# A change to a kernel

A Trainium2 kernel in raw Bass for eight cores. Each change is traced through the code before it is run; then its result is given, and at the end why.

## The inputs

The reference program's inputs, by name, type and shape, before any split over the cores:

~~~text
L0_attn_x: float32 [8, 512, 128]
L0_attn_w_qkv: float32 [384, 128]
L0_attn_w_proj: float32 [128, 128]
L0_attn_b_proj: float32 [128]
L0_ffn_Wr: float32 [128, 8]
L0_ffn_br: float32 [8]
L0_ffn_W1: float32 [8, 128, 128]
L0_ffn_b1: float32 [8, 128]
L0_ffn_W2: float32 [8, 128, 128]
L0_ffn_b2: float32 [8, 128]
L1_attn_Wq: float32 [128, 128]
L1_attn_bq: float32 [128]
L1_attn_Wk: float32 [128, 128]
L1_attn_bk: float32 [128]
L1_attn_Wv: float32 [128, 128]
L1_attn_bv: float32 [128]
L1_attn_Wo: float32 [128, 128]
L1_attn_bo: float32 [128]
L1_ffn_w_gate: float32 [352, 128]
L1_ffn_w_up: float32 [352, 128]
L1_ffn_w_down: float32 [128, 352]
~~~

## The kernel

This version passes the check below. Parts that the changes do not touch are left out, as marked.

~~~python
from contextlib import ExitStack
import concourse.bass as bass
from concourse import mybir
CORES = 8
P = 128
T, D = 512, 128
NT = T // P
H, DH = 16, 8
HG = 4
G = H // HG
E = 8
CAP = CORES * T // E
I = 352
IP = 384
IC = IP // P
BLOCK = 16
U = H * NT
LAG = 26
PVLAG = 2
HALF = T // 2
PAIR = 2
S_RING, RING = 2, 3
P_RING = 4
ROWS = 64
HP = H // 2
QPART = (0, 0, 0, 1, 1, 2)
KPART = (0, 1, 2, 0, 1, 0)
ROW_ORDER = (0, 1, 3, 4, 5, 2)
FIRST_ROW_ORDER = (0, 3, 5, 1, 4, 2)
NEG = len(QPART)
ROW_LOADS = NEG + 1
SQUARE = 32
EPS = 1e-5
BIG = -3.0e38
F32, BF16 = mybir.dt.float32, mybir.dt.bfloat16
I32, U32 = mybir.dt.int32, mybir.dt.uint32
ALU = mybir.AluOpType
ACT = mybir.ActivationFunctionType
X = mybir.AxisListType.X
OWN, LAST = 0, CORES
UNITS = range(CORES + 1)
START = [n * U for n in range(CORES)] + [(CORES + 3) * U]
ATTENTION = [(at + 16 * g, (kind, g)) for g in range(G) for at, kind in (
    (15, "negsplit"), (19, "neg"), (44, "o"), (46, "osum"), (48, "oscale"))] + [(98, ("oback",)), (100, ("proj",))]
PREPARE = [
    (-72, ("load",)), (-60, ("stats", 0)), (-58, ("ln", 0)), (-52, ("xT", 0)), (-48, ("q",)), (-45, ("qsplit",)),
    (-43, ("k",)), (-40, ("ksplit",)), (-24, ("v",)), (-18, ("xb",)),
] + [(-33 + 7 * g, ("rows", g)) for g in range(G)]
ROUTE = [(102, ("stats", 2)), (104, ("ln", 2)), (113, ("xT", 2)), (117, ("logits",)), (119, ("top",)),
         (121, ("argmax",)), (123, ("tally",))]
EXPERTS = [(122, ("gate",)), (124, ("maskT",)), (124, ("xg",)), (128, ("xgT",))]
EXPERTS += [(U * (2 + e // 4) + (6, 26, 43, 57)[e % 4], ("h", e)) for e in range(E)]
YSTEP = (U * 4 + 6, U * 4 + 43, (LAST - 1) * U + 101, (LAST - 1) * U + 101)
EXPERTS += [(YSTEP[t], ("y", t)) for t in range(NT)]
EXPERTS += [(YSTEP[t] + (13 if t > 1 else 1), ("gated", t)) for t in range(NT)]
PREPARE_LAST = [
    (-60, ("count",)), (-59, ("x2",)), (-43, ("stats", 1)), (-42, ("ln", 1)), (-38, ("xT", 1)), (-36, ("k",)),
    (-35, ("q",)), (-34, ("qsplit",)), (-34, ("ksplit",)), (-31, ("v",)), (-30, ("xb",)),
] + [(-33, ("rows", g)) for g in range(G)]
GATED = [
    (107, ("stats", 3)), (108, ("ln", 3)), (109, ("xmax",)), (110, ("fqx",)), (111, ("fmx",)), (120, ("xqT",)),
    (122, ("silu", 0)), (122, ("up", 0)), (123, ("silu", 1)), (123, ("up", 1)), (124, ("hid", 0)), (125, ("hid", 1)),
    (126, ("hmax", 0)), (127, ("silu", 2)), (127, ("up", 2)), (128, ("hscale", 0)), (129, ("silu", 3)),
    (129, ("up", 3)), (130, ("hrec", 0)), (131, ("hid", 2)), (132, ("hlow", 0)), (133, ("fqh", 0)), (134, ("hid", 3)),
    (135, ("hmax", 1)), (136, ("hmagic", 0)), (137, ("fmh", 0)), (138, ("hscale", 1)), (139, ("hrec", 1)),
    (140, ("hlow", 1)), (141, ("fqh", 1)), (142, ("hmagic", 1)), (143, ("fmh", 1)), (144, ("hqT", 0)),
    (145, ("hqT", 1)), (147, ("hqT", 2)), (148, ("hqT", 3)), (149, ("down", 0)), (150, ("down", 1)),
]
WEIGHTS = [(65, ("wscale",)), (67, ("wval",)), (78, ("wmagic",)), (80, ("wround",)), (103, ("wT", 0)), (118, ("wT", 1)),
           (122, ("wT", 2))]
LATER = [(22, ("loads", 0)), (38, ("loads", 1)), (U + 6, ("biases", 0)), (2 * U + 6, ("biases", 1)),
         (3 * U + 6, ("biases", 2)), (4 * U + 6, ("biases", 3)), (5 * U + 6, ("raw",)), (5 * U + 40, ("place",))]
WARM = {
    OWN: [(-57, ("warm", 14, "consts")), (-23, ("warm", 30, "v"))],
    LAST - 1: [(99, ("warm", 5, "turned")), (112, ("warm", 4, "rstd2")), (114, ("warm", 3, "xn2")),
               (118, ("warm", 5, "logits"))],
    LAST: [(-59, ("warm", 7, "count")), (-43, ("warm", 5, "stats1")), (-39, ("warm", 4, "rstd1")),
           (99, ("warm", 5, "turned")), (107, ("warm", 5, "summed")), (108, ("warm", 5, "var3")),
           (108, ("warm", 5, "rstd3")), (111, ("warm", 5, "xrec")), (112, ("warm", 7, "xm")), (121, ("warm", 3, "xq")),
           (130, ("warm", 5, "hamax0")), (133, ("warm", 5, "hrec0")), (135, ("warm", 5, "hamax1")),
           (140, ("warm", 5, "hrec1")), (141, ("warm", 5, "hv1")), (143, ("warm", 5, "hm1"))],
}
def pieces_of(unit):
    if unit == OWN + 1:
        return sorted([(-START[unit] - 32, ("load",))] + ATTENTION + PREPARE[1:] + ROUTE, key=lambda s: s[0])
    return (ATTENTION + (PREPARE_LAST + GATED if unit == LAST else PREPARE + ROUTE)
            + (EXPERTS + LATER if unit == OWN else []) + (WEIGHTS if unit == LAST - 1 else []) + WARM.get(unit, []))
SCHEDULE = sorted(((START[unit] + at, piece, unit) for unit in UNITS for at, piece in pieces_of(unit)),
                  key=lambda s: s[0])
STEPS = range(SCHEDULE[0][0], SCHEDULE[-1][0] + 1)
AT_STEP = {step: [] for step in STEPS}
for _at, _piece, _unit in SCHEDULE:
    AT_STEP[_at].append((_piece, _unit))
FILLING = ("neg", "proj", "xT", "q", "k", "v", "logits", "count", "maskT", "xgT", "h", "y", "xqT",
           "silu", "up", "hqT", "down", "wT")
BANKS = RING + S_RING * PAIR
def tile_at(step, lag):
    for unit in UNITS:
        if 0 <= step - lag - START[unit] < U:
            return unit, step - lag - START[unit]
    return None
def banks():
    of, turn, wide = {}, 0, 0
    for step in STEPS:
        at = tile_at(step, LAG)
        if at and at[1] % PAIR == 0:
            for n in range(PAIR):
                of[("turned", at[1] + n), at[0]] = turn % RING
                turn += 1
        for piece, unit in AT_STEP[step]:
            if piece[0] in FILLING:
                if tile_at(step, 0):
                    of[piece, unit] = turn % RING
                    turn += 1
                elif tile_at(step, LAG):
                    of[piece, unit] = RING + wide % (BANKS - RING)
                    wide += 1
                else:
                    of[piece, unit] = wide % BANKS
                    wide += 1
    return of
BANK = banks()
SOURCE = {("h", 0): ("xgT",), ("y", 0): ("h", E - 1), ("silu", 0): ("xqT",), ("down", 0): ("hqT", 1),
          ("down", 1): ("hqT", NT - 1), ("logits",): ("xT", 2)}
XN_READER, _last = {}, None
for _, _piece, _unit in SCHEDULE:
    if _piece[0] == "ln" and _last:
        XN_READER[_piece, _unit] = _last
    if _piece[0] == "xT":
        _last = _piece, _unit
def layer_of(unit):
    return int(unit == LAST)
def columns_at(step):
    found = []
    for half in range(2):
        at = tile_at(step, LAG + PVLAG + 2 * half)
        if at and at[1] % HG == HG - 1:
            whole = tile_at(step - 2 * half, 0) is not None
            if not (whole and half):
                found.append((at[0], at[1] // HG, slice(HALF * half, T if whole else HALF * (half + 1))))
    return found
def pair_place(unit, u):
    return (unit * U + u) // PAIR % S_RING
def vector_does(step, piece, unit):
    return (tile_at(step, 0) is None and (step > 0 or unit == OWN)
            and (piece, unit) not in ((("ksplit",), LAST), (("fqh", 0), LAST), (("fmh", 0), LAST)))
def scalar_rounds(step, unit):
    return tile_at(step, 0) is None and (step > 0 or unit == OWN)
def ordinals():
    n, of = {}, {}
    def event(kind, *key):
        of[(kind,) + key] = n.get(kind, 0)
        n[kind] = n.get(kind, 0) + 1
    for step in STEPS:
        if at := tile_at(step, 0):
            if at[1] % PAIR == 0:
                event("pair", at[0], at[1] // PAIR)
        if (at := tile_at(step, LAG)) and at[1] % PAIR == 0:
            for u in range(at[1], at[1] + PAIR):
                event(("fill", BANK[("turned", u), at[0]]), ("turned", u), at[0])
        for unit, block, cols in columns_at(step):
            if cols.stop == T:
                event("block", unit, block)
        for piece, unit in AT_STEP[step]:
            if (piece, unit) in BANK:
                event(("fill", BANK[piece, unit]), piece, unit)
            event(("piece", piece), unit)
# ... lines 168 to 172 left out
ORDINAL = ordinals()
def upto(kind, *at):
    return ORDINAL[(kind,) + at] + 1
def times(piece, unit):
    return ORDINAL[("piece", piece), unit] + 1
def fills(piece, unit):
    return ORDINAL[("fill", BANK[piece, unit]), piece, unit] + 1
def two_layers(nc, x, wq0, wk0, wv0, wp0, bp0, wr, br, w1, b1, w2, b2,
               wq1, bq1, wk1, bk1, wv1, bv1, wo1, bo1, wg, wu, wd, earlier, out):
    with ExitStack() as ctx:
        def sb(name, shape, dt=F32):
            return ctx.enter_context(nc.sbuf_tensor(name, shape, dt))
        def sem(name):
            return ctx.enter_context(nc.semaphore(name))
# ... lines 187 to 189 left out
        before = sb("before", [P, P], BF16)
# ... lines 191 to 218 left out
        negmax = sb("negmax", [P, 2, U])
        negrest = sb("negrest", [P, 2, 2, NT])
        negparts = sb("negparts", [P, P], BF16)
        negparts_by_part = negparts[:, 0:HG * 3 * NT].rearrange("p (a h n t) -> p n a h t", a=2, h=2, n=3)
# ... lines 223 to 235 left out
        stats = sb("stats", [P, NT, 6])
# ... lines 237 to 262 left out
        xamax, xscale, xrec = (sb(f"x{n}", [P, NT * D // BLOCK]) for n in ("amax", "scale", "rec"))
# ... lines 264 to 267 left out
        hid, hqT = (hidden[:, at:at + n * w].rearrange("p (n w) -> p n w", n=n)
                    for at, n, w in ((0, NT, I), (NT * I, NT, IP)))
        hamax, hscale, hrec = (sb(f"h{n}", [P, NT, I // BLOCK]) for n in ("amax", "scale", "rec"))
        xv = hidden[:, 0:T].rearrange("p (t d) -> p t d", t=NT)
        xm = hm.rearrange("p n w -> p (n w)")[:, 0:T].rearrange("p (t d) -> p t d", t=NT)
        raw, wval, wmagic = (sb(name, [P, 3, IP])[:] for name in ("raw", "wval", "wmagic"))
        wgrid = wval
        def bank(name, *n):
            return ctx.enter_context(nc.psum_tensor(name, [P, *n, T], F32))
# ... lines 277 to 297 left out
        max_done = sem("max_done")
# ... lines 299 to 306 left out
        negparts_ready = sem("negparts_ready")
        neg_rows = [sem(f"neg_rows{n}") for n in range(HG)]
# ... lines 309 to 337 left out
        SCALE = (float(DH) ** -0.5, float(D) ** -0.5)
        N_FIRST, N_CONSTS = 3, 6
# ... lines 340 to 350 left out
        def rows_in(unit):
            return 16 * (ROW_LOADS * (unit // 2 + 1) - 1)
        def by_group(w, g):
            return w.rearrange("k (d g b a) -> k g a d b", g=G, b=2, a=2)[:, g]
        def norm_of(n, unit):
            return (x0, x2, x1_own if unit == OWN else x1, x3)[n]
        def bcast(m, n):
            return m.unsqueeze(len(m.shape)).to_broadcast(list(m.shape) + [n])
        def blocks(m, d):
            return m.rearrange("p t (b k) -> p t b k", k=BLOCK)
        def wait_copied(engine, piece, unit):
            engine.wait_ge(copied[BANK[piece, unit]], fills(piece, unit))
        def wait_filled(engine, piece, unit):
            engine.wait_ge(filled[BANK[piece, unit]], fills(piece, unit))
        def wait_bank_free(engine, piece, unit):
            if fills(piece, unit) > 1:
                engine.wait_ge(copied[BANK[piece, unit]], fills(piece, unit) - 1)
        def split_in_three(engine, op, part, src, rest, done, first=True):
            if first:
                op.tensor_tensor(part(0), src, one[:].to_broadcast(list(src.shape)), ALU.mult).then_inc(done, 1)
                engine.drain()
            op.tensor_tensor(rest, src, part(0), ALU.subtract)
            second_and_third(engine, op, part, rest, done)
        def second_and_third(engine, op, part, rest, done):
            engine.drain()
            op.tensor_scalar(part(1), rest, 1.0, 0.0, ALU.mult, ALU.add).then_inc(done, 1)
            engine.drain()
            op.tensor_tensor(part(2), rest, part(1), ALU.subtract).then_inc(done, 1)
        def round_to_grid(engine, op, val, magic):
            op.tensor_tensor(val, val, magic, ALU.add)
            engine.drain()
            op.tensor_tensor(val, val, magic, ALU.subtract)
            engine.drain()
        def elementwise(engine, op, step, piece, unit):
# ... lines 385 to 416 left out
            if kind == "xb":
# ... lines 418 to 421 left out
                if unit >= 2:
                    wait_copied(engine, ("proj",), unit - 2)
                layer = layer_of(unit)
                op.tensor_tensor(xb[unit % 2][:], norm_of(layer, unit)[:],
# ... lines 426 to 446 left out
            if kind == "fmh":
# ... lines 448 to 450 left out
                for t in range(ts.start, ts.stop):
                    op.tensor_tensor(blocks(hq[:, t:t + 1, 0:I], I), blocks(hid[:, t:t + 1, :], I),
                                     bcast(hscale[:, t:t + 1, :], BLOCK), ALU.mult).then_inc(hq_ready[piece[1]], 1)
        block = ctx.enter_context(nc.Block())
        @block.sync
        def _(sp):
            for step in STEPS:
                for piece, unit in AT_STEP[step]:
# ... lines 459 to 479 left out
                    if kind == "rows":
# ... lines 481 to 485 left out
                        if unit >= 2 and g == 0:
                            wait_filled(sp, ("turned", U - 1), unit - 2)
                        if at := tile_at(step, 0):
                            sp.wait_ge(max_done, upto("pair", at[0], at[1] // PAIR))
                        of_group = slice(2 * g, 2 * g + 2)
                        source = slice(32 * g, 32 * (g + 1))
                        for n in FIRST_ROW_ORDER if unit == OWN else ROW_ORDER:
                            sp.wait_ge(parts_ready[0], 3 * unit + QPART[n] + 1)
                            sp.wait_ge(parts_ready[1], 3 * unit + KPART[n] + 1)
                            q_and_k = slice(QPART[n], 3 + KPART[n] + 1, 3 + KPART[n] - QPART[n])
                            sp.dma_start(qkx[slot][n::8, of_group, :, :], parts[source, q_and_k, :])\
                              .then_inc(qk_rows[slot][g], 16)
                        if unit >= 2:
                            sp.dma_start(qkx[slot][NEG::8, of_group, 0, :], zeros[source, :])\
                              .then_inc(qk_rows[slot][g], 16)
                    if kind == "neg":
                        g = piece[1]
                        wait_copied(sp, piece, unit)
                        for a in range(2):
                            first = ROWS * a + NEG
                            for h in range(2):
                                at = 3 * NT * (2 * a + h)
                                sp.dma_start(qx[slot][first:first + 8 * 3:8, 2 * g + h, :],
                                             negT[at:at + 3 * NT, :]).then_inc(neg_rows[2 * a + h], 16)
            for a in range(2):
                wait_copied(sp, ("down", a), LAST)
                ts = slice(2 * a, 2 * a + 2)
                sp.dma_start(out.rearrange("(p t) d -> p t d", t=NT)[:, ts, :], y_out[:, ts, :]).then_inc(stored, 16)
            sp.wait_ge(stored, 2 * 16)
        @block.gpsimd
        def _(pool):
            gp = nc.gpsimd
            gp.memset(ident[:], 0.0)
            gp.memset(identb[:], 0.0)
            gp.memset(zeros[:], 0.0).then_inc(consts_ready, 1)
            pool.drain()
            for m in (ident, identb):
                gp.affine_select(out=m[:], in_=m[:], compare_op=ALU.not_equal, fill=1.0, base=0,
                                 pattern=[[-1, P]], channel_multiplier=1).then_inc(consts_ready, 1)
            def other_constants():
                for n in range(2):
                    gp.memset(vx[n][:], 0.0)
                    pool.drain()
                    gp.memset(vx[n][:, :, :, DH:DH + 1], 1.0).then_inc(rows_fixed, 1)
                gp.memset(upto_here[:], 1.0)
                gp.memset(before[:], 1.0)
                gp.memset(onesb[:], 1.0)
                gp.memset(elsewhere[:], 0.0)
                pool.drain()
                gp.affine_select(out=upto_here[:], in_=upto_here[:], compare_op=ALU.is_ge, fill=0.0, base=0,
                                 pattern=[[1, P]], channel_multiplier=-1).then_inc(consts_ready, 1)
                gp.affine_select(out=before[:], in_=before[:], compare_op=ALU.is_gt, fill=0.0, base=0,
                                 pattern=[[1, P]], channel_multiplier=-1).then_inc(consts_ready, 1)
                gp.affine_select(out=elsewhere[:], in_=elsewhere[:], compare_op=ALU.not_equal, fill=BIG, base=0,
                                 pattern=[[1, E], [0, P]], channel_multiplier=-1).then_inc(consts_ready, 1)
                gp.iota(iota8[:], pattern=[[0, NT], [1, E]], base=0, channel_multiplier=0).then_inc(iota_ready, 1)
                gp.memset(b2_sb[:], 0.0)
                gp.memset(chosenT[:], 0.0)
                gp.memset(otherT[:], 0.0)
                gp.memset(raw, 0.0)
                pool.drain()
                gp.memset(wval[:, 0, 0:1], 0.0).then_inc(raw_zeroed, 1)
            for step in STEPS:
                for piece, unit in AT_STEP[step]:
                    kind = piece[0]
                    if kind == "ln":
                        n = piece[1]
                        if (piece, unit) in XN_READER:
                            wait_copied(pool, *XN_READER[piece, unit])
                        pool.wait_ge(var_ready, upto("var", unit, n))
                        gp.tensor_scalar(var_eps[:, n, :], moments[:, n, :, 1], EPS, 0.0, ALU.add, ALU.add)
                        pool.drain()
                        gp.tensor_tensor(rstd[:, n, :], var_eps[:, n, :], power[:], ALU.pow)\
                          .then_inc(rstd_ready[n], 1)
                        if n == 3:
                            gp.memset(hq[:, :, I:IP], 0.0).then_inc(hq_padded, 1)
                        if (piece, unit) == (("ln", 0), 0):
                            other_constants()
                    if kind == "negsplit":
                        g = piece[1]
                        pool.wait_ge(max_done, upto("pair", unit, 8 * g + 7))
                        if upto("neg", unit, g) > 1:
                            for h in range(HG):
                                pool.wait_ge(neg_rows[h], 16 * (upto("neg", unit, g) - 1))
                        neg = negmax[:, unit % 2, 16 * g:16 * (g + 1)].rearrange("p (h t a) -> p a h t", a=2, h=2)
                        split_in_three(pool, gp, lambda n: negparts_by_part[:, n], neg, negrest[:], negparts_ready)
                    if kind == "place":
                        pool.wait_ge(weights_in[1], 16 * len(loads[1]))
                        for j in range(2):
                            for g in range(G):
                                last = gp.tensor_copy(wqk[1][j][:, 32 * g:32 * (g + 1)], by_group(wqk_in[1][j], g))
                        last.then_inc(placed[1], 1)
                    if kind == "wval":
                        pool.wait_ge(w_scaled, 1)
                        gp.tensor_tensor(blocks(wval, IP), blocks(raw, IP), bcast(wrec[:], BLOCK), ALU.mult)\
                          .then_inc(w_valued, 1)
                    if kind == "wround":
                        pool.wait_ge(w_magic, 1)
                        gp.tensor_tensor(wval, wval, wmagic, ALU.add)
                        pool.drain()
# ... lines 586 to 591 left out
        @block.scalar
        def _(act):
            sc = nc.scalar
            act.wait_ge(qkv_weights_in, 16 * len(qkv_loads))
            for j in range(2):
                for g in range(G):
                    last = sc.activation(wqk[0][j][:, 32 * g:32 * (g + 1)], by_group(wqk_in[0][j], g), ACT.Copy)
            last.then_inc(placed[0], 1)
            for step in STEPS:
                at = tile_at(step, LAG)
                if at and at[1] % PAIR == 0:
                    for unit, u in ((at[0], at[1] + n) for n in range(PAIR)):
                        b, hh = u // HG, u % HG
                        bank = BANK[("turned", u), unit]
                        wait_filled(act, ("turned", u), unit)
                        if hh == 0 and upto("block", unit, b) > P_RING:
                            act.wait_ge(block_done, upto("block", unit, b) - P_RING)
                        sc.activation(prob[:, b % P_RING, hh, :], ps_side[bank], ACT.Exp).then_inc(copied[bank], 1)
                for piece, unit in AT_STEP[step]:
                    kind, side = piece[0], BANK.get((piece, unit), 0)
                    ps, ps_copied = ps_side[side], copied[side]
                    if kind == "neg":
                        wait_filled(act, piece, unit)
                        if upto("neg", unit, piece[1]) > 1:
                            for h in range(HG):
                                act.wait_ge(neg_rows[h], 16 * (upto("neg", unit, piece[1]) - 1))
                        sc.activation(negT[:], ps[0:HG * 3 * NT, 0:P // 2].bitcast(BF16), ACT.Copy)\
                          .then_inc(ps_copied, 1)
                    if kind in ("xT", "xgT", "xqT"):
                        dst = xgT if kind == "xgT" else xT
                        wait_filled(act, piece, unit)
                        sc.activation(dst[:], ps[:], ACT.Copy).then_inc(ps_copied, 1)
                    if kind in ("q", "k"):
                        layer, j = layer_of(unit), "qk".index(kind)
                        wait_filled(act, piece, unit)
                        scale = SCALE[layer] if j == 0 else 1.0
                        if layer == 1 and j == 0:
                            act.wait_ge(bias_scaled, 1)
                        bias = 0.0 if layer == 0 else bq1s[:] if j == 0 else bqk1[:, 1:2]
                        if scalar_rounds(step, unit):
# ... lines 632 to 636 left out
                    if kind == "v" and unit != LAST:
                        if unit < 2:
                            act.wait_ge(rows_fixed, unit + 1)
                        wait_filled(act, piece, unit)
                        sc.activation(vx[unit % 2][:, :, :, 0:DH],
                                      ps[:].rearrange("p (t h j) -> p t h j", t=NT, j=DH), ACT.Copy)\
                          .then_inc(ps_copied, 1)
                    if kind == "gate":
                        act.wait_ge(shifted_ready, 1)
                        sc.activation(expl[:], shifted[:], ACT.Exp).then_inc(expl_ready, 1)
                    if kind == "h":
                        e = piece[1]
                        if e == 0:
                            act.wait_ge(weights_in[0], 16 * len(loads[0]))
                        wait_filled(act, piece, unit)
                        sc.activation(hT[:, e, :], ps[:], ACT.Relu, bias=b1_sb[:, e:e + 1]).then_inc(ps_copied, 1)
                    if kind == "maskT":
                        act.wait_ge(raw_zeroed, 1)
                        wait_filled(act, piece, unit)
                        sc.activation(chosenT[0:E, :], ps[0:E, :], ACT.Copy)
                        sc.activation(otherT[0:E, :], ps[0:E, :], ACT.Copy, bias=1.0, scale=-1.0)\
                          .then_inc(ps_copied, 1)
                    if kind == "silu":
                        wait_filled(act, piece, unit)
                        sc.activation(silu2[:, piece[1], :], ps[:, 0:I], ACT.Tanh, scale=0.5).then_inc(tanh_ready, 1)
                    if kind == "hqT":
                        wait_filled(act, piece, unit)
                        sc.activation(hqT[:, piece[1], :], ps[:, 0:IP], ACT.Copy).then_inc(ps_copied, 1)
                    if kind == "wT":
                        n = piece[1]
                        wait_filled(act, piece, unit)
                        dst = wgu_T[:, n, 0:I] if n < 2 else wd_T[:].rearrange("p c k -> p (c k)")
                        sc.activation(dst, ps[:, 0:dst.shape[1]], ACT.Copy).then_inc(ps_copied, 1)
        @block.tensor
        def _(pe):
            te = nc.tensor
            pe.wait_ge(consts_ready, N_FIRST)
            def wait_side_free(step, piece, unit):
                wait_bank_free(pe, piece, unit)
                if BANK[piece, unit] >= RING and unit > OWN:
                    done = upto("pair", unit if unit == LAST and step > START[LAST] else LAST - 1, U // PAIR - 1)
                    pe.wait_ge(max_done, done)
                source = ("xT", layer_of(unit)) if piece[0] in ("q", "k", "v") else SOURCE.get(piece)
                if source and BANK[source, unit] != BANK[piece, unit]:
                    wait_copied(pe, source, unit)
            def turn(ps, ps_filled, src):
                for t in range(NT):
                    last = te.transpose(ps[:, P * t:P * (t + 1)], src(t), ident[:])
                last.then_inc(ps_filled, 1)
            def keep_warm(n):
                for _ in range(n):
                    te.matmul(ps_pv[:], identb[:], zeros[:], start=True, stop=True)
            def event(name, unit):
                return {
                    "consts": (consts_ready, N_FIRST),
                    "turned": (pv_read, upto("o", unit, G - 1)),
                    "v": (qkv_weights_in, 16 * len(qkv_loads)), "xn2": (xn_ready[2], LAST),
                    "rstd1": (rstd_ready[1], 1), "rstd2": (rstd_ready[2], LAST), "rstd3": (rstd_ready[3], 1),
                    "stats1": (stats_ready, upto("var", LAST, 1)), "var3": (var_ready, upto("var", LAST, 3)),
                    "logits": (copied[BANK[("logits",), LAST - 1]], fills(("logits",), LAST - 1)),
                    "count": (copied[BANK[("count",), LAST]], fills(("count",), LAST)),
                    "summed": (copied[BANK[("proj",), LAST]], fills(("proj",), LAST)),
                    "xrec": (xrec_ready, 1), "xm": (xm_ready, 1), "xq": (xq_ready, 1),
                    "hamax0": (hamax_ready, 1), "hamax1": (hamax_ready, 2),
                    "hrec0": (hrec_ready, 1), "hrec1": (hrec_ready, 2), "hv1": (hv_ready, 2), "hm1": (hm_ready, 2),
                }[name]
            for step in STEPS:
                at = tile_at(step, 0)
                if at and at[1] % PAIR == 0:
                    unit, u = at
                    slot, h2, qt, place = unit % 2, u // PAIR // NT, u // PAIR % NT, pair_place(unit, u)
                    if u % (HG * NT) == 0:
                        pe.wait_ge(qk_rows[slot][u // (HG * NT)], rows_in(unit))
                    if u == 0:
                        if unit in (OWN, LAST):
                            for n in range(RING, BANKS):
# ... lines 713 to 715 left out
                                if fill:
                                    pe.wait_ge(copied[n], fill)
                    if upto("pair", unit, u // PAIR) > S_RING:
                        pe.wait_ge(max_done, upto("pair", unit, u // PAIR) - S_RING)
                    scores = [(ps_s[place][:, a, :], qx[slot][ROWS * a:ROWS * (a + 1), h2, P * qt:P * (qt + 1)],
                               kx[slot][ROWS * a:ROWS * (a + 1), h2, :]) for a in range(2)]
                    warm = 2 if unit == OWN and u < LAG else 0
                else:
                    scores, warm = [], 0
                at = tile_at(step, LAG)
                turned = at is not None and at[1] % PAIR == 0
                if turned:
                    unit, u = at
                    slot, g, kt, hh = unit % 2, u // 16, u // HG % NT, u % HG
                    h2 = 2 * g + hh // 2
                    if kt == 0:
                        for a in range(2):
                            pe.wait_ge(neg_rows[2 * a + hh // 2], 16 * upto("neg", unit, g))
                for a in range(2):
                    if turned:
                        bank, rows = BANK[("turned", u + a), unit], slice(ROWS * a, ROWS * (a + 1))
                        wait_bank_free(pe, ("turned", u + a), unit)
                        te.matmul(ps_side[bank], kx[slot][rows, h2, P * kt:P * (kt + 1)], qx[slot][rows, h2, :],
                                  start=True, stop=True).then_inc(filled[bank], 1)
                    if scores:
                        out, q, k = scores[1 - a]
                        last = te.matmul(out, q, k, start=True, stop=True)
                        if a:
                            last.then_inc(scores_ready, 1)
                keep_warm(warm)
                for unit, b, cols in columns_at(step):
                    g, kt = b // NT, b % NT
                    if cols.start == 0:
                        if b == 0:
                            wait_copied(pe, ("v",), unit)
                        if kt == 0 and upto("o", unit, g) > 1:
                            pe.wait_ge(pv_read, upto("o", unit, g) - 1)
                        wait_copied(pe, ("turned", HG * b + HG - 1), unit)
                    for hh in range(HG):
                        last = te.matmul(ps_pv[32 * hh:32 * (hh + 1), cols], vx[unit % 2][:, kt, HG * g + hh, :],
                                         prob[:, b % P_RING, hh, cols], start=(kt == cols.start == 0),
                                         stop=(kt == NT - 1 and cols.stop == T))
                    if cols.stop == T:
                        last.then_inc(block_done, 1)
                for piece, unit in AT_STEP[step]:
                    kind, side, layer = piece[0], BANK.get((piece, unit), 0), layer_of(unit)
                    ps, ps_filled = ps_side[side], filled[side]
                    if kind in FILLING:
                        wait_side_free(step, piece, unit)
                    if kind == "warm":
                        if unit > OWN:
                            wait_copied(pe, ("turned", U - 1), unit if step > START[unit] else unit - 1)
                        pe.wait_ge(*event(piece[2], unit))
                        keep_warm(piece[1])
                    if kind == "neg":
                        pe.wait_ge(negparts_ready, 3 * upto("neg", unit, piece[1]))
                        te.transpose(ps[:, 0:P // 2].bitcast(BF16),
                                     negparts[:], identb[:]).then_inc(ps_filled, 1)
                    if kind == "proj":
                        if unit == 0:
                            pe.wait_ge(weights_in[0], 16 * len(loads[0]))
                        pe.wait_ge(oT_ready, unit + 1)
                        for t in range(NT):
                            last = te.matmul(ps[:, P * t:P * (t + 1)], oT[:, P * t:P * (t + 1)], wo[layer][:],
                                             start=True, stop=True)
                        last.then_inc(ps_filled, 1)
                    if kind == "xT":
                        pe.wait_ge(xn_ready[piece[1]], times(piece, unit))
                        turn(ps, ps_filled, lambda t: xn[:, t, :])
                    if kind in ("q", "k"):
                        if unit in (OWN, LAST):
                            pe.wait_ge(placed[layer], 1)
                        te.matmul(ps[:], wqk[layer]["qk".index(kind)][:], xT[:], start=True, stop=True)\
                          .then_inc(ps_filled, 1)
                    if kind == "v":
                        if unit in (OWN, LAST):
                            pe.wait_ge(*((weights_in[1], 16 * len(loads[1])) if layer else
                                         (qkv_weights_in, 16 * len(qkv_loads))))
                        for t in range(NT):
# ... lines 795 to 802 left out
                    if kind == "count":
                        pe.wait_ge(tally_ready, 1)
                        for t in range(NT):
                            for of in range(NT):
# ... lines 807 to 812 left out
                    if kind == "maskT":
                        pe.wait_ge(mask_ready, 1)
                        pe.wait_ge(consts_ready, N_CONSTS)
                        for t in range(NT):
                            last = te.transpose(ps[0:E, P * t:P * (t + 1)], own_mask[:, t, :], ident[:])
                        last.then_inc(ps_filled, 1)
                    if kind == "xgT":
                        pe.wait_ge(xg_ready, 1)
                        turn(ps, ps_filled, lambda t: xg[:, t, :])
                    if kind == "h":
# ... lines 823 to 833 left out
                    if kind == "xqT":
                        pe.wait_ge(xq_ready, 1)
                        turn(ps, ps_filled, lambda t: xq[:, t, :])
                    if kind in ("silu", "up"):
# ... lines 838 to 840 left out
                    if kind == "hqT":
                        t = piece[1]
                        pe.wait_ge(hq_ready[t // 2], t % 2 + 1)
                        pe.wait_ge(hq_padded, 1)
                        for c in range(IC):
                            last = te.transpose(ps[:, P * c:P * (c + 1)], hq[:, t, P * c:P * (c + 1)], ident[:])
# ... lines 847 to 854 left out
                    if kind == "wT":
                        n = piece[1]
                        pe.wait_ge(w_ready, 1)
                        for c in range(IC):
                            rows = P if n == 2 else min(P, I - P * c)
# ... lines 860 to 863 left out
        def _(dve):
            ve = nc.vector
            def maxima(amax, src):
                return ve.tensor_reduce(amax, src, X, ALU.max, apply_absolute_value=True)
            def scale_of(scale, amax):
                return ve.tensor_scalar(scale, amax, 1.0 / 6.0, 1e-12, ALU.mult, ALU.max)
            def lowered(rec):
                return ve.tensor_scalar(rec, rec, 1.0 - 2.0 ** -24, None, ALU.mult)
            def scales(amax, scale, rec):
                dve.drain()
                scale_of(scale, amax)
                dve.drain()
                ve.reciprocal(rec, scale)
                dve.drain()
                return lowered(rec)
            def magic_of(magic, val):
                ve.tensor_scalar(magic.bitcast(U32), val.bitcast(U32), 0x7F800000, None, ALU.bitwise_and)
                dve.drain()
                return ve.tensor_scalar(magic, magic, 1.0, 1.5 * 2.0 ** 22, ALU.max, ALU.mult)
            def start_rows(slot):
                ve.memset(qx[slot].bitcast(U32), 0)
                ve.memset(kx[slot].bitcast(U32), 0x3F803F80).then_inc(ones_rows, 1)
            ve.memset(power[:], -0.5)
            ve.memset(one[:], 1.0)
            ve.memset(negparts[:], 0.0)
            ve.memset(tally[:], 0.0)
            for step in STEPS:
                at = tile_at(step, 0)
                if at and at[1] % PAIR == PAIR - 1:
                    unit, u = at
                    dve.wait_ge(scores_ready, upto("pair", unit, u // PAIR))
                    ve.tensor_reduce(negmax[:, unit % 2, u + 1 - PAIR:u + 1], ps_s[pair_place(unit, u)][:], X,
                                     ALU.max, negate=True).then_inc(max_done, 1)
# ... lines 897 to 1066 left out
def _by_place(w):
    return w.reshape(H, DH, -1).transpose(1, 0, 2).reshape(D, -1)
def _by_turned(w):
    return w.reshape(G, HG, DH, -1).transpose(1, 0, 2, 3).reshape(D, -1)
def kernel(L0_attn_x, L0_attn_w_qkv, L0_attn_w_proj, L0_attn_b_proj, L0_ffn_Wr, L0_ffn_br, L0_ffn_W1, L0_ffn_b1,
# ... lines 1072 to 1096 left out
    args = {name[3:]: nc.dram_tensor(name, array.shape, mybir.dt.from_np(array.dtype), kind="ExternalInput").ap()
            for name, array in maps[0].items()}
    args["out"] = nc.dram_tensor("out_0", (T, D), F32, kind="ExternalOutput").ap()
# ... lines 1100 to 1103 left out
~~~

## The check

Each version is built for the chip and then run in the instruction-level simulator with its race detector on. The run must end, and the outputs must be finite and agree with the reference within bounds. A version can fail by a data race, a semaphore race, a deadlock, NaN or inf, wrong values, a read of memory that it has not written, or a refusal by the build. The simulator fills memory that was never written with NaN and refuses most reads of bytes that still belong to an earlier tile. The race detector takes semaphore waits and drains, with what follows from them, as order. Queue order serves between TensorE's matmuls and transposes, except in the row-tile case below; on another engine it does not order a compute instruction's write after an earlier compute instruction's read, whatever the distance. It also counts as data races, when nothing orders them, two engines on one PSUM bank and 32-partition quadrant, reads included; two matmuls from different row tiles of one tiling mode into one bank and quadrant; and two Pool instructions in which different Q7 cores both read or both write the same 16 partitions, the cores being counted from each operand's start partition. A wait on an engine's compute instruction covers its earlier compute instructions. Most reads of SBUF or PSUM bytes last written under another tensor's name are refused, padding included.

## Change 1, to the kernel above

~~~diff
--- before.py
+++ after.py
@@ -17,6 +17,7 @@
 U = H * NT
 LAG = 26
 PVLAG = 2
+LAST_LAG, LAST_PVLAG = 16, 8
 HALF = T // 2
 PAIR = 2
 S_RING, RING = 2, 3
@@ -42,6 +43,9 @@
 START = [n * U for n in range(CORES)] + [(CORES + 3) * U]
 ATTENTION = [(at + 16 * g, (kind, g)) for g in range(G) for at, kind in (
     (15, "negsplit"), (19, "neg"), (44, "o"), (46, "osum"), (48, "oscale"))] + [(98, ("oback",)), (100, ("proj",))]
+ATTENTION_LAST = [(at + 8 * q, (kind, q)) for q in range(H // PAIR) for at, kind in ((7, "negsplit"), (11, "neg"))]
+ATTENTION_LAST += [(at + (16 * g if g < G - 1 else 42), (kind, g)) for g in range(G) for at, kind in (
+    (40, "o"), (42, "osum"), (44, "oscale"))] + [(88, ("oback",)), (90, ("proj",))]
 PREPARE = [
     (-72, ("load",)), (-60, ("stats", 0)), (-58, ("ln", 0)), (-52, ("xT", 0)), (-48, ("q",)), (-45, ("qsplit",)),
     (-43, ("k",)), (-40, ("ksplit",)), (-24, ("v",)), (-18, ("xb",)),
@@ -58,13 +62,13 @@
     (-35, ("q",)), (-34, ("qsplit",)), (-34, ("ksplit",)), (-31, ("v",)), (-30, ("xb",)),
 ] + [(-33, ("rows", g)) for g in range(G)]
 GATED = [
-    (107, ("stats", 3)), (108, ("ln", 3)), (109, ("xmax",)), (110, ("fqx",)), (111, ("fmx",)), (120, ("xqT",)),
-    (122, ("silu", 0)), (122, ("up", 0)), (123, ("silu", 1)), (123, ("up", 1)), (124, ("hid", 0)), (125, ("hid", 1)),
-    (126, ("hmax", 0)), (127, ("silu", 2)), (127, ("up", 2)), (128, ("hscale", 0)), (129, ("silu", 3)),
-    (129, ("up", 3)), (130, ("hrec", 0)), (131, ("hid", 2)), (132, ("hlow", 0)), (133, ("fqh", 0)), (134, ("hid", 3)),
-    (135, ("hmax", 1)), (136, ("hmagic", 0)), (137, ("fmh", 0)), (138, ("hscale", 1)), (139, ("hrec", 1)),
-    (140, ("hlow", 1)), (141, ("fqh", 1)), (142, ("hmagic", 1)), (143, ("fmh", 1)), (144, ("hqT", 0)),
-    (145, ("hqT", 1)), (147, ("hqT", 2)), (148, ("hqT", 3)), (149, ("down", 0)), (150, ("down", 1)),
+    (97, ("stats", 3)), (98, ("ln", 3)), (99, ("xmax",)), (100, ("fqx",)), (101, ("fmx",)), (110, ("xqT",)),
+    (112, ("silu", 0)), (112, ("up", 0)), (113, ("silu", 1)), (113, ("up", 1)), (114, ("hid", 0)), (115, ("hid", 1)),
+    (116, ("hmax", 0)), (117, ("silu", 2)), (117, ("up", 2)), (118, ("hscale", 0)), (119, ("silu", 3)),
+    (119, ("up", 3)), (120, ("hrec", 0)), (121, ("hid", 2)), (122, ("hlow", 0)), (123, ("fqh", 0)), (124, ("hid", 3)),
+    (125, ("hmax", 1)), (126, ("hmagic", 0)), (127, ("fmh", 0)), (128, ("hscale", 1)), (129, ("hrec", 1)),
+    (130, ("hlow", 1)), (131, ("fqh", 1)), (132, ("hmagic", 1)), (133, ("fmh", 1)), (134, ("hqT", 0)),
+    (135, ("hqT", 1)), (137, ("hqT", 2)), (138, ("hqT", 3)), (139, ("down", 0)), (140, ("down", 1)),
 ]
 WEIGHTS = [(65, ("wscale",)), (67, ("wval",)), (78, ("wmagic",)), (80, ("wround",)), (103, ("wT", 0)), (118, ("wT", 1)),
            (122, ("wT", 2))]
@@ -75,15 +79,15 @@
     LAST - 1: [(99, ("warm", 5, "turned")), (112, ("warm", 4, "rstd2")), (114, ("warm", 3, "xn2")),
                (118, ("warm", 5, "logits"))],
     LAST: [(-59, ("warm", 7, "count")), (-43, ("warm", 5, "stats1")), (-39, ("warm", 4, "rstd1")),
-           (99, ("warm", 5, "turned")), (107, ("warm", 5, "summed")), (108, ("warm", 5, "var3")),
-           (108, ("warm", 5, "rstd3")), (111, ("warm", 5, "xrec")), (112, ("warm", 7, "xm")), (121, ("warm", 3, "xq")),
-           (130, ("warm", 5, "hamax0")), (133, ("warm", 5, "hrec0")), (135, ("warm", 5, "hamax1")),
-           (140, ("warm", 5, "hrec1")), (141, ("warm", 5, "hv1")), (143, ("warm", 5, "hm1"))],
+           (89, ("warm", 5, "turned")), (97, ("warm", 5, "summed")), (98, ("warm", 5, "var3")),
+           (98, ("warm", 5, "rstd3")), (101, ("warm", 5, "xrec")), (102, ("warm", 7, "xm")), (111, ("warm", 3, "xq")),
+           (120, ("warm", 5, "hamax0")), (123, ("warm", 5, "hrec0")), (125, ("warm", 5, "hamax1")),
+           (130, ("warm", 5, "hrec1")), (131, ("warm", 5, "hv1")), (133, ("warm", 5, "hm1"))],
 }
 def pieces_of(unit):
     if unit == OWN + 1:
         return sorted([(-START[unit] - 32, ("load",))] + ATTENTION + PREPARE[1:] + ROUTE, key=lambda s: s[0])
-    return (ATTENTION + (PREPARE_LAST + GATED if unit == LAST else PREPARE + ROUTE)
+    return ((ATTENTION_LAST if unit == LAST else ATTENTION) + (PREPARE_LAST + GATED if unit == LAST else PREPARE + ROUTE)
             + (EXPERTS + LATER if unit == OWN else []) + (WEIGHTS if unit == LAST - 1 else []) + WARM.get(unit, []))
 SCHEDULE = sorted(((START[unit] + at, piece, unit) for unit in UNITS for at, piece in pieces_of(unit)),
                   key=lambda s: s[0])
@@ -99,10 +103,33 @@
         if 0 <= step - lag - START[unit] < U:
             return unit, step - lag - START[unit]
     return None
+def turned_at(step):
+    for unit in UNITS:
+        u = step - (LAST_LAG if unit == LAST else LAG) - START[unit]
+        if 0 <= u < U:
+            return unit, u
+    return None
+def turned_tile(unit, u):
+    g, kt, h, a = (u // 16, u // 2 % 4, u // 8 % 2, u % 2) if unit == LAST else (u // 16, u // 4 % 4, u // 2 % 2, u % 2)
+    return NT * g + kt, 2 * h + a
+def last_of(unit, b):
+    return 16 * (b // NT) + 9 + 2 * (b % NT) if unit == LAST else HG * b + HG - 1
+def summed_at(step):
+    for unit in UNITS:
+        for b in range(U // HG):
+            at = START[unit] + HG * b + HG - 1 + LAG + PVLAG
+            if unit == LAST:
+                at = START[unit] + LAST_LAG + (HG * b + HG - 1 + LAST_PVLAG if b < U // HG - NT else
+                                               last_of(unit, b) + PVLAG)
+            if step == at:
+                return unit, b
+    return None
+def neg_count(unit, n, h):
+    return unit * G + (n // 2 + int(n % 2 >= h) if unit == LAST else n + 1)
 def banks():
     of, turn, wide = {}, 0, 0
     for step in STEPS:
-        at = tile_at(step, LAG)
+        at = turned_at(step)
         if at and at[1] % PAIR == 0:
             for n in range(PAIR):
                 of[("turned", at[1] + n), at[0]] = turn % RING
@@ -112,7 +139,7 @@
                 if tile_at(step, 0):
                     of[piece, unit] = turn % RING
                     turn += 1
-                elif tile_at(step, LAG):
+                elif turned_at(step):
                     of[piece, unit] = RING + wide % (BANKS - RING)
                     wide += 1
                 else:
@@ -133,11 +160,11 @@
 def columns_at(step):
     found = []
     for half in range(2):
-        at = tile_at(step, LAG + PVLAG + 2 * half)
-        if at and at[1] % HG == HG - 1:
+        at = summed_at(step - 2 * half)
+        if at:
             whole = tile_at(step - 2 * half, 0) is not None
             if not (whole and half):
-                found.append((at[0], at[1] // HG, slice(HALF * half, T if whole else HALF * (half + 1))))
+                found.append((at[0], at[1], slice(HALF * half, T if whole else HALF * (half + 1))))
     return found
 def pair_place(unit, u):
     return (unit * U + u) // PAIR % S_RING
@@ -155,7 +182,7 @@
         if at := tile_at(step, 0):
             if at[1] % PAIR == 0:
                 event("pair", at[0], at[1] // PAIR)
-        if (at := tile_at(step, LAG)) and at[1] % PAIR == 0:
+        if (at := turned_at(step)) and at[1] % PAIR == 0:
             for u in range(at[1], at[1] + PAIR):
                 event(("fill", BANK[("turned", u), at[0]]), ("turned", u), at[0])
         for unit, block, cols in columns_at(step):
@@ -365,6 +392,12 @@
         def wait_bank_free(engine, piece, unit):
             if fills(piece, unit) > 1:
                 engine.wait_ge(copied[BANK[piece, unit]], fills(piece, unit) - 1)
+        def wait_sent(engine, unit, n):
+            if upto("neg", unit, n) > 1:
+                before = (unit, n - 1) if n else (unit - 1, G - 1)
+                for h in range(HG):
+                    if neg_count(*before, h % 2):
+                        engine.wait_ge(neg_rows[h], 16 * neg_count(*before, h % 2))
         def split_in_three(engine, op, part, src, rest, done, first=True):
             if first:
                 op.tensor_tensor(part(0), src, one[:].to_broadcast(list(src.shape)), ALU.mult).then_inc(done, 1)
@@ -499,11 +532,11 @@
                             sp.dma_start(qkx[slot][NEG::8, of_group, 0, :], zeros[source, :])\
                               .then_inc(qk_rows[slot][g], 16)
                     if kind == "neg":
-                        g = piece[1]
+                        g, hs = (piece[1] // 2, [piece[1] % 2]) if unit == LAST else (piece[1], range(2))
                         wait_copied(sp, piece, unit)
                         for a in range(2):
                             first = ROWS * a + NEG
-                            for h in range(2):
+                            for h in hs:
                                 at = 3 * NT * (2 * a + h)
                                 sp.dma_start(qx[slot][first:first + 8 * 3:8, 2 * g + h, :],
                                              negT[at:at + 3 * NT, :]).then_inc(neg_rows[2 * a + h], 16)
@@ -562,13 +595,14 @@
                         if (piece, unit) == (("ln", 0), 0):
                             other_constants()
                     if kind == "negsplit":
-                        g = piece[1]
-                        pool.wait_ge(max_done, upto("pair", unit, 8 * g + 7))
-                        if upto("neg", unit, g) > 1:
-                            for h in range(HG):
-                                pool.wait_ge(neg_rows[h], 16 * (upto("neg", unit, g) - 1))
-                        neg = negmax[:, unit % 2, 16 * g:16 * (g + 1)].rearrange("p (h t a) -> p a h t", a=2, h=2)
-                        split_in_three(pool, gp, lambda n: negparts_by_part[:, n], neg, negrest[:], negparts_ready)
+                        of = 8 if unit == LAST else 16
+                        first, last = of * piece[1], of * (piece[1] + 1)
+                        pool.wait_ge(max_done, upto("pair", unit, last // PAIR - 1))
+                        wait_sent(pool, unit, piece[1])
+                        hs = slice(first // 8 % 2, first // 8 % 2 + of // 8)
+                        neg = negmax[:, unit % 2, first:last].rearrange("p (h t a) -> p a h t", a=2, t=NT)
+                        split_in_three(pool, gp, lambda n: negparts_by_part[:, n, :, hs], neg, negrest[:, :, hs],
+                                       negparts_ready)
                     if kind == "place":
                         pool.wait_ge(weights_in[1], 16 * len(loads[1]))
                         for j in range(2):
@@ -598,10 +632,10 @@
                     last = sc.activation(wqk[0][j][:, 32 * g:32 * (g + 1)], by_group(wqk_in[0][j], g), ACT.Copy)
             last.then_inc(placed[0], 1)
             for step in STEPS:
-                at = tile_at(step, LAG)
+                at = turned_at(step)
                 if at and at[1] % PAIR == 0:
                     for unit, u in ((at[0], at[1] + n) for n in range(PAIR)):
-                        b, hh = u // HG, u % HG
+                        b, hh = turned_tile(unit, u)
                         bank = BANK[("turned", u), unit]
                         wait_filled(act, ("turned", u), unit)
                         if hh == 0 and upto("block", unit, b) > P_RING:
@@ -612,9 +646,7 @@
                     ps, ps_copied = ps_side[side], copied[side]
                     if kind == "neg":
                         wait_filled(act, piece, unit)
-                        if upto("neg", unit, piece[1]) > 1:
-                            for h in range(HG):
-                                act.wait_ge(neg_rows[h], 16 * (upto("neg", unit, piece[1]) - 1))
+                        wait_sent(act, unit, piece[1])
                         sc.activation(negT[:], ps[0:HG * 3 * NT, 0:P // 2].bitcast(BF16), ACT.Copy)\
                           .then_inc(ps_copied, 1)
                     if kind in ("xT", "xgT", "xqT"):
@@ -722,15 +754,17 @@
                     warm = 2 if unit == OWN and u < LAG else 0
                 else:
                     scores, warm = [], 0
-                at = tile_at(step, LAG)
+                at = turned_at(step)
                 turned = at is not None and at[1] % PAIR == 0
                 if turned:
                     unit, u = at
-                    slot, g, kt, hh = unit % 2, u // 16, u // HG % NT, u % HG
+                    b, hh = turned_tile(unit, u)
+                    slot, g, kt = unit % 2, b // NT, b % NT
                     h2 = 2 * g + hh // 2
                     if kt == 0:
                         for a in range(2):
-                            pe.wait_ge(neg_rows[2 * a + hh // 2], 16 * upto("neg", unit, g))
+                            pe.wait_ge(neg_rows[2 * a + hh // 2],
+                                       16 * neg_count(unit, h2 if unit == LAST else g, hh // 2))
                 for a in range(2):
                     if turned:
                         bank, rows = BANK[("turned", u + a), unit], slice(ROWS * a, ROWS * (a + 1))
@@ -750,7 +784,7 @@
                             wait_copied(pe, ("v",), unit)
                         if kt == 0 and upto("o", unit, g) > 1:
                             pe.wait_ge(pv_read, upto("o", unit, g) - 1)
-                        wait_copied(pe, ("turned", HG * b + HG - 1), unit)
+                        wait_copied(pe, ("turned", last_of(unit, b)), unit)
                     for hh in range(HG):
                         last = te.matmul(ps_pv[32 * hh:32 * (hh + 1), cols], vx[unit % 2][:, kt, HG * g + hh, :],
                                          prob[:, b % P_RING, hh, cols], start=(kt == cols.start == 0),
~~~

### Trace

1. The diff in order.
- `LAST_LAG, LAST_PVLAG = 16, 8`: new lags for unit 8.
- `ATTENTION_LAST`: eight negsplit/neg pieces instead of four; new steps for o, osum, oscale, oback, proj.
- `GATED` and `WARM[LAST]`: entries from 97 on (warm from 89) move ten steps earlier.
- `pieces_of`: chooses `ATTENTION_LAST`.
- New `turned_at`, `turned_tile`, `last_of`, `summed_at`, `neg_count`: tile order, block end, PV step, neg_rows counts.
- `banks`, `columns_at`, `ordinals`: use the new functions, so they touch `BANK`, the fill counts and the block counts.
- `wait_sent`: waits on `neg_rows` before negparts and negT are reused.
- SP neg DMAs: only one h per piece in unit 8.
- Pool negsplit: slices of `negmax`, `negparts`, `negrest`.
- Scalar: exp tile mapping into `prob`; neg copy waits.
- PE: turned mapping, neg_rows waits, and the wait before PV.

2. Does the neg split for unit 8 take the right columns? Scores use `h2 = u // PAIR // NT`, so negmax column u is (h2, qt, a). Piece q takes 8q to 8q+7, which is h2 = q. The wait is pair 4q+3, its last pair. `hs` is slice(q%2, q%2+1), and both `negparts_by_part[:, n, :, hs]` and `negrest[:, :, hs]` have shape p,2,1,4, like `neg`. For other units `hs` is slice(0, 2) and pair 8g+7 remains. SP writes `qx[..., 2*g+h]` with g = q//2 and h = q%2, again h2 = q, whose score matmuls have been read by the maximum. These shapes and indices agree.

3. Do the neg_rows counts agree? Before unit 8 each semaphore has 32 loads. `neg_count(8, 0, 0)` is 33 and `neg_count(8, 0, 1)` is 32; n=1 gives 33 and 33; n=2 gives 34 and 33; n=7 gives 36 and 36. SP increments only `neg_rows[2*a + h]` with h = q%2, so the counts match. negT is overwritten only after `wait_sent` covers piece n-1. Since n-1 waited for n-2 in turn, two loads on one semaphore are never in flight together. PE waits at kt = 0 for `neg_count(unit, h2, hh // 2)`, for h2 = 3: 32+1+1 = 34, the second load of h = 1. This closes.

4. Tile order in unit 8. `turned_tile` gives u=0,1: kt 0, hh 0,1; u=6: kt 3, hh 0; u=8: kt 0, hh 2; u=15: kt 3, hh 3. `last_of` for b=0 is 9 and for b=3 is 15, the true last tiles. So all four `prob` slots of a group are opened within its first eight tiles. The guard is `if hh == 0 and upto("block", unit, b) > P_RING: act.wait_ge(block_done, upto("block", unit, b) - P_RING)`. It sits at u = 16g+2kt and covers the later hh writes of that block.

5. Does PE reach the block sums in time? Steps relative to START[LAST]:
- Block b < 12 is summed at 16+4b+11: b=0 at 27, b=3 at 39, b=7 at 55, b=9 at 63, b=10 at 67, b=11 at 71.
- Group 1: exp of u=22 (kt 3, b=7) needs block 3, summed at 39, while its matmul is at step 38. At 38 PE fills u=22 and u=23. Neg piece q=3 takes a turn at step 35, so the turns run 19, neg, 20, 21, 22, 23. The bank of 22 was neg's and that of 23 was u=20's. Exp of u=20 needs block 2, summed at 35. PE passes, reaches 39, and block 3 is done. First trip closes.
- Group 2: u=38 needs block 7 at step 55, matmul at 54. Neg q=5 at 51 sits in the same relative place. It closes likewise.

6. Group 3 differs, because `columns_at` makes whole sums only while `tile_at(step - 2*half, 0)` is not None, that is below 64. Block 10 is halved at 67 and 69, block 11 at 71 and 73. `block_done` rises only under `if cols.stop == T`, so block 11 counts at step 73. Do the exps of group 3 still get it?
- u=48 needs block 8 (59), u=50 needs block 9 (63), u=52 needs block 10 (69), u=54 needs block 11 (73).
- For u=54: kt = 27%4 = 3, h = 6%2 = 0, a = 0, so b = 15 and hh = 0. `upto("block", 8, 15)` is 128+16 = 144; the wait is 140, exactly block 11's increment.

7. Which banks does PE need before step 73? After step 63 only turned tiles advance `turn`: a filling piece in steps 64 to 79 takes `RING + wide % (BANKS - RING)`. That covers neg q=7 at 67. So from u=48 on the banks repeat every three tiles. Step 68: u=52, 53. Step 70: u=54 takes the bank of 51 and u=55 that of 52; exp 52 needs block 10, issued at 69, so both go. Step 72 has u=56 and u=57: u=56 takes the bank of u=53, which is copied. u=57 takes the bank of u=54.

8. At step 72 PE runs `wait_bank_free(pe, ("turned", u + a), unit)` for u=57: `copied[bank]` must reach the exp of u=54. The scalar engine is held before that exp by `block_done >= 140`. The 140th increment hangs on the second half of block 11, in the `columns_at` loop of step 73. PE issues it after step 72's turned matmuls. PE waits on ACT at u=57, and ACT waits on PE's step 73.

9. Can anything else break the cycle? `block_done` is incremented only by the PV matmuls in the printed PE code, and no block beyond 11 precedes step 73. The wait is on PE's own in-order stream: the Trainium skill's tensor engine page says matmuls start and complete in program order, and only weight loads are pulled ahead. `copied` of a ring bank gets one increment per fill, and the exp of u=54 is the only copy of its fill. Was `block_done` short before the change? There u=4b waits for block b-4. In steps after START+LAG its increment falls by 4(b-4)+3+2+2 = 4b-9, earlier than 4b, so the old order had room; the new order opens b=15 at 54 while block 11 ends at 57.

10. Remaining places. The split halves of blocks 12 to 15 fall at 75/77, 77/79, 79/81 and 81/83. At step 77 block 13's first half precedes block 12's second. The start flag is only on block 12's first half. It clears the bits of the bank and quadrant, so block 12's second half overwrites and block 13 accumulates on other columns; the sums would be right. `o` for g=2 at 72 follows a block that ends at 73 on another engine, and g=3 at 82 one that ends at 83; the vector lines for it are left out, so nothing is claimed there. Neg piece 7 in a score bank waits for pair 31, already covered by `max_done`.

11. Weighing: the counts, slices and accumulation order close. The cycle of steps 6 to 8 is reached on every schedule, since it depends on program order and counts alone, and nothing earlier was found. The forecast is that execution stops in the last unit, with PE at turned tile 57 and the scalar engine at the exp of tile 54.

Verdict before the run: it deadlocks (chance of passing: 3 in 100).

### Result

The version deadlocked.

~~~text
DeadlockException: Deadlock detected!
simulate(): machine quiescent with 40 timeline(s) still parked — deadlock:
  core 0 I-1008: parked on SemWait { wait: SyncWait { sync_type: semaphore, id: 144, ant_name: Some("copied5"), wait_mode: sem_ge_imm, wait_value: Some(6), wait_reg: None }, receive_overhead_ns: 0 }
  core 0 I-1912: parked on SemWait { wait: SyncWait { sync_type: semaphore, id: 146, ant_name: Some("var_ready"), wait_mode: sem_ge_imm, wait_value: Some(18), wait_reg: None }, receive_overhead_ns: 35 }
  core 0 I-3569: parked on SemWait { wait: SyncWait { sync_type: semaphore, id: 119, ant_name: Some("block_done"), wait_mode: sem_ge_imm, wait_value: Some(140), wait_reg: None }, receive_overhead_ns: 8 }
[cut]
~~~

## Trying a fix

Steps 6 to 8 found this: I-3569, parked on `block_done` at 140, is the scalar engine's wait before the exp of tile 54. Block 11 must finish before step 72. Setting `LAST_PVLAG` to 6 sums its halves at 69 and 71; 7 would end at 72, behind tile 57.

~~~diff
--- before.py
+++ after.py
@@ -18,5 +18,5 @@
 LAG = 26
 PVLAG = 2
-LAST_LAG, LAST_PVLAG = 16, 8
+LAST_LAG, LAST_PVLAG = 16, 6
 HALF = T // 2
 PAIR = 2
~~~

With 6, block 11 counts at step 71, before tile 57 at 72. Each group's first block is summed at 16g+25, just after tile 16g+9 at 16g+24, so no sum precedes its tiles. Block 4 moves to 41, still after ("o", 0) at 40. Group 1 needs blocks 0 to 3, now summed at 25 to 37, before its tiles. The left-out vector lines remain the main risk, as a race there could have been hidden. Chance of passing: 88 in 100.

The patched version passed the check.

The run confirms that summing block 11 two steps earlier removes the deadlock, and that no second fault shows in the check; it was not run on a chip. The patch cures the fault and gives up two steps of slack before the sums of blocks 0 to 11. "Each group's first block is summed at 16g+25" fails for group 3, whose block 12 stays at 75. "Before its tiles" is too broad for group 1: its first tiles are at 32, while blocks 2 and 3 are summed at 33 and 37. Each is summed before the tile that reuses its slot, at 36 and 38, which is all that the guard needs. That I-3569 is "the scalar engine's wait" is inferred.

## Why change 1 failed

The deciding rule comes from the code: each engine meets its waits in program order, so an increment that PE issues later cannot free a bank for which PE already waits. Before the change the tile order protected these lines: block b opened at tile 4b, after the halved sum of block b-4. A chip would hang too: the waits are unsatisfiable, a cause that the Trainium skill's hang-debugging page lists. Not run there.

The trace in hindsight. The forecast of a deadlock was right, and steps 6 to 8 decided it. The parked `block_done` wait confirms the value, but its line does not name the engine. It fits the scalar engine's wait, and the vector engine's `o` for group 2, whose lines are left out, may wait for the same count. Step 10 left those vector lines unjudged. The patched version passed with the steps of `o`, `osum` and `oscale` unchanged; the failing order itself stopped before the check could settle that doubt.

To carry over. When a change reorders tiles so that ring slots open earlier, compare for every group the point in program order at which the old slot's final, possibly halved, sum is issued with the point at which the producer engine next needs a bank held by the blocked consumer.
